# Reordering of the ScalarE, VectorE and TensorE streams through the embedding, attention, router and first expert tiles, with the filler matmuls moved

A Trainium2 kernel in raw Bass, reviewed for correctness before it was run.

## The reference

~~~python
import numpy as np
import jax
import jax.numpy as jnp
def _softmax(x, axis=-1):
    return jax.nn.softmax(x, axis=axis)
def _gelu(x):
    return jax.nn.gelu(x, approximate=True)
def _silu(x):
    return jax.nn.silu(x)
def _sigmoid(x):
    return jax.nn.sigmoid(x)
def _layernorm(x, axis=-1, eps=1e-05):
    m = jnp.mean(x, axis=axis, keepdims=True)
    v = jnp.var(x, axis=axis, keepdims=True)
    return (x - m) / jnp.sqrt(v + eps)
def _scatter_add(tgt, idx, src, axis=0):
    return tgt.at[idx].add(src)
def _segment_sum(src, seg, n):
    return jax.ops.segment_sum(src, seg, n)
kernel_name = 'mk_vit_tower_d1_tok_img1024_r4_a7ff59'
def setup_inputs(seed: int=0):
    np.random.seed(seed)
    _w = jnp.asarray
    def _rec_inputs():
        import jax
        import jax.numpy as jnp
        _rk = jax.random.key(seed)
        x = -0.000222058 + 0.999998 * jax.random.normal(jax.random.fold_in(_rk, 1), (64, 3, 64, 64), jnp.float32)
        return x
    x = _rec_inputs()
    def _L0_tok_setup():
        import jax, jax.numpy as jnp
        import numpy as np
        P = 16
        C = 3
        D = 256
        def _patchify(x, p):
            B, Cc, H, W = x.shape
            gh, gw = (H // p, W // p)
            x = x.reshape(B, Cc, gh, p, gw, p)
            x = x.transpose(0, 2, 4, 1, 3, 5)
            return x.reshape(B, gh * gw, Cc * p * p)
        key = jax.random.key(seed)
        k1, k2, k3, k4, k5 = jax.random.split(key, 5)
        patch_dim = C * P * P
        s1 = 1.0 / np.sqrt(patch_dim)
        s2 = 1.0 / np.sqrt(D)
        return {'x': jax.random.normal(k1, (32, C, 128, 128), dtype=jnp.float32), 'W1': jax.random.uniform(k2, (patch_dim, D), jnp.float32, -s1, s1), 'b1': jax.random.uniform(k3, (D,), jnp.float32, -s1, s1), 'W2': jax.random.uniform(k4, (D, D), jnp.float32, -s2, s2), 'b2': jax.random.uniform(k5, (D,), jnp.float32, -s2, s2)}
    _L0_tok_all = _L0_tok_setup()
    _L0_tok_in = {k: v for k, v in _L0_tok_all.items() if k in ('W1', 'b1', 'W2', 'b2')}
    del _L0_tok_all
    def _L0_attn_setup():
        import jax, jax.numpy as jnp
        import numpy as np
        import math
        B_SZ, L, D, S = (4, 1024, 256, 64)
        def _blelloch_exclusive_scan(a, b):
            def combine(p, q):
                pa, pb = p
                qa, qb = q
                return (pa * qa, pa * qb + pb)
            _, b_inc = jax.lax.associative_scan(combine, (a, b), axis=1)
            return jnp.concatenate([jnp.zeros_like(b_inc[:, :1]), b_inc[:, :-1]], axis=1)
        key = jax.random.key(seed)
        k0, k1, k2, k3 = jax.random.split(key, 4)
        x = jax.random.normal(k0, (B_SZ, L, D), dtype=jnp.float32)
        B_w = jax.random.normal(k1, (S, D), dtype=jnp.float32) * (1.0 / math.sqrt(D))
        C_w = jax.random.normal(k2, (D, S), dtype=jnp.float32) * (1.0 / math.sqrt(S))
        gate_w = jax.random.normal(k3, (D, D), dtype=jnp.float32) * (1.0 / math.sqrt(D))
        gate_b = jnp.zeros((D,), dtype=jnp.float32)
        log_decay = jnp.full((D,), math.log(0.9), dtype=jnp.float32)
        return {'x': x, 'B_w': B_w, 'C_w': C_w, 'gate_w': gate_w, 'gate_b': gate_b, 'log_decay': log_decay}
    _L0_attn_all = _L0_attn_setup()
    _L0_attn_in = {k: v for k, v in _L0_attn_all.items() if k in ('B_w', 'C_w', 'gate_w', 'gate_b', 'log_decay')}
    del _L0_attn_all
    def _L0_ffn_setup():
        import jax, jax.numpy as jnp
        import numpy as np
        key = jax.random.key(seed)
        ks = jax.random.split(key, 6)
        B, L, D, E = (4, 512, 256, 4)
        H = 4 * D
        x = jax.random.normal(ks[0], (B, L, D), dtype=jnp.float32)
        rW1 = jax.random.normal(ks[1], (D, 2 * D), dtype=jnp.float32) * (2.0 / D) ** 0.5
        rb1 = jnp.zeros((2 * D,), dtype=jnp.float32)
        rW2 = jax.random.normal(ks[2], (2 * D, E), dtype=jnp.float32) * (2.0 / (2 * D)) ** 0.5
        rb2 = jnp.zeros((E,), dtype=jnp.float32)
        We1 = jax.random.normal(ks[3], (E, D, H), dtype=jnp.float32) * (2.0 / D) ** 0.5
        be1 = jnp.zeros((E, H), dtype=jnp.float32)
        We2 = jax.random.normal(ks[4], (E, H, D), dtype=jnp.float32) * (2.0 / H) ** 0.5
        be2 = jnp.zeros((E, D), dtype=jnp.float32)
        return {'x': x, 'rW1': rW1, 'rb1': rb1, 'rW2': rW2, 'rb2': rb2, 'We1': We1, 'be1': be1, 'We2': We2, 'be2': be2}
    _L0_ffn_all = _L0_ffn_setup()
    _L0_ffn_in = {k: v for k, v in _L0_ffn_all.items() if k in ('rW1', 'rb1', 'rW2', 'rb2', 'We1', 'be1', 'We2', 'be2')}
    del _L0_ffn_all
    return {'x': x, 'L0_tok_W1': _L0_tok_in['W1'], 'L0_tok_b1': _L0_tok_in['b1'], 'L0_tok_W2': _L0_tok_in['W2'], 'L0_tok_b2': _L0_tok_in['b2'], 'L0_attn_B_w': _L0_attn_in['B_w'], 'L0_attn_C_w': _L0_attn_in['C_w'], 'L0_attn_gate_w': _L0_attn_in['gate_w'], 'L0_attn_gate_b': _L0_attn_in['gate_b'], 'L0_attn_log_decay': _L0_attn_in['log_decay'], 'L0_ffn_rW1': _L0_ffn_in['rW1'], 'L0_ffn_rb1': _L0_ffn_in['rb1'], 'L0_ffn_rW2': _L0_ffn_in['rW2'], 'L0_ffn_rb2': _L0_ffn_in['rb2'], 'L0_ffn_We1': _L0_ffn_in['We1'], 'L0_ffn_be1': _L0_ffn_in['be1'], 'L0_ffn_We2': _L0_ffn_in['We2'], 'L0_ffn_be2': _L0_ffn_in['be2']}
def reference(x, L0_tok_W1, L0_tok_b1, L0_tok_W2, L0_tok_b2, L0_attn_B_w, L0_attn_C_w, L0_attn_gate_w, L0_attn_gate_b, L0_attn_log_decay, L0_ffn_rW1, L0_ffn_rb1, L0_ffn_rW2, L0_ffn_rb2, L0_ffn_We1, L0_ffn_be1, L0_ffn_We2, L0_ffn_be2):
    import jax
    import jax.numpy as jnp
    def _L0_tok_ref(x, W1, b1, W2, b2):
        import jax, jax.numpy as jnp
        import numpy as np
        P = 16
        C = 3
        D = 256
        def _patchify(x, p):
            B, Cc, H, W = x.shape
            gh, gw = (H // p, W // p)
            x = x.reshape(B, Cc, gh, p, gw, p)
            x = x.transpose(0, 2, 4, 1, 3, 5)
            return x.reshape(B, gh * gw, Cc * p * p)
        patches = _patchify(x, P)
        h = jax.nn.silu(jnp.einsum('blk,kd->bld', patches, W1) + b1)
        return jnp.einsum('bld,de->ble', h, W2) + b2
    def _L0_attn_ref(x, B_w, C_w, gate_w, gate_b, log_decay):
        import jax, jax.numpy as jnp
        import numpy as np
        import math
        B_SZ, L, D, S = (4, 1024, 256, 64)
        def _blelloch_exclusive_scan(a, b):
            def combine(p, q):
                pa, pb = p
                qa, qb = q
                return (pa * qa, pa * qb + pb)
            _, b_inc = jax.lax.associative_scan(combine, (a, b), axis=1)
            return jnp.concatenate([jnp.zeros_like(b_inc[:, :1]), b_inc[:, :-1]], axis=1)
        Bu = jnp.einsum('bld,sd->bls', x, B_w)
        Bu_proj = jnp.einsum('bls,ds->bld', Bu, C_w)
        decay = jax.nn.sigmoid(log_decay)
        a = jnp.broadcast_to(decay, Bu_proj.shape)
        h = _blelloch_exclusive_scan(a, Bu_proj)
        gate = jax.nn.sigmoid(jnp.einsum('bld,ed->ble', x, gate_w) + gate_b)
        return gate * h
    def _L0_ffn_ref(x, rW1, rb1, rW2, rb2, We1, be1, We2, be2):
        import jax, jax.numpy as jnp
        import numpy as np
        E = We1.shape[0]
        top_k = min(2, E)
        rh = jax.nn.gelu(x @ rW1 + rb1, approximate=False)
        router_logits = rh @ rW2 + rb2
        router_probs = jax.nn.softmax(router_logits, axis=-1)
        expert_weights, expert_indices = jax.lax.top_k(router_probs, top_k)
        one_hot = jax.nn.one_hot(expert_indices, E, dtype=x.dtype)
        token_mask = one_hot.sum(axis=2)
        combine_w = (one_hot * expert_weights[..., None]).sum(axis=2)
        out = jnp.zeros_like(x)
        for e in range(E):
            xi = x * token_mask[..., e:e + 1]
            h = jax.nn.gelu(xi @ We1[e] + be1[e], approximate=False)
            yo = h @ We2[e] + be2[e]
            out = out + yo * combine_w[..., e:e + 1]
        return out
    h = _L0_tok_ref(x, L0_tok_W1, L0_tok_b1, L0_tok_W2, L0_tok_b2)
    h = h + _L0_attn_ref(_layernorm(h, axis=-1), L0_attn_B_w, L0_attn_C_w, L0_attn_gate_w, L0_attn_gate_b, L0_attn_log_decay)
    h = h + _L0_ffn_ref(_layernorm(h, axis=-1), L0_ffn_rW1, L0_ffn_rb1, L0_ffn_rW2, L0_ffn_rb2, L0_ffn_We1, L0_ffn_be1, L0_ffn_We2, L0_ffn_be2)
    return h
_drawn_inputs = setup_inputs
def setup_inputs(seed=0):
    import zlib
    import numpy as np
    out = dict(_drawn_inputs(seed))
    spreads = {'L0_attn_gate_b': (0.0, 0.1),
     'L0_attn_log_decay': (-0.10536051541566849, 0.2),
     'L0_ffn_rb1': (0.0, 0.1),
     'L0_ffn_rb2': (0.0, 0.1),
     'L0_ffn_be1': (0.0, 0.1),
     'L0_ffn_be2': (0.0, 0.1)}
    factors = {}
    for name, (base, spread) in spreads.items():
        noise = np.random.default_rng([zlib.crc32(name.encode()), seed]).standard_normal(out[name].shape)
        drawn = base * np.exp(spread * noise) if base else spread * noise
        out[name] = jnp.asarray(drawn.astype(out[name].dtype))
    for name, factor in factors.items():
        out[name] = (out[name] * factor).astype(out[name].dtype)
    return out
~~~

## The kernel before

This version passed the check below.

Parts that the change does not touch are left out, as marked.

~~~python
import concourse.bass as bass
from concourse import mybir
TOKENS, D, KP, S, R, E, HID = 1024, 256, 768, 64, 512, 4, 1024
SEQ = 16
P = 128
G = TOKENS // P
HT = TOKENS // 2
DC, KC, RC, HC = D // P, KP // P, R // P, HID // P
TOPK = 2
NT = (TOPK * TOKENS + E * (P - 1)) // P
TILE_BITS = P.bit_length() - 1
NTP = NT + 1
EPS = 1e-5
C_IDENT, C_IOTA, C_TRI, C_ONES = 0, 128, 256, 384
C_IOTA20 = 512
C_THR8 = C_IOTA20 + NTP
C_TOK1 = C_THR8 + G
C_PAD = C_TOK1 + G
C_ORDER = C_PAD + 1
C_RESET = C_ORDER + E * 2 * E
C_NEGHALF = C_RESET + E * G
C_COLS = C_NEGHALF + G
V_B1, V_GB, V_LD, V_RB1, V_RW2 = 0, DC, 2 * DC, 3 * DC, 3 * DC + RC
V_COLS = V_RW2 + RC * E
def tower(nc, xT, w1, w2, b2, bw, cw, gw, rw1, rb2, we1, be1, we2, be2, vecs, consts, out):
    f32, f32r, i32 = mybir.dt.float32, mybir.dt.float32r, mybir.dt.int32
    ALU = mybir.AluOpType
    ACT = mybir.ActivationFunctionType
    AX = mybir.AxisListType
    BASE = 16512
    KB = 1024
    def place(name, shape, at, dt=f32):
        return nc.alloc_sbuf_tensor_at(name, [P] + shape, dt, offset=BASE + int(at * KB))
    w1e_hi = place("w1e_hi", [E, DC, HID], 0, f32r)
    w1e_raw = place("w1e_raw", [E, DC, HID], 32)
# ... lines 36 to 38 left out
    w2e_lo = place("w2e_lo", [E, HC, D], 96, f32r)
    x_hi = place("x_hi", [KC, TOKENS], 64, f32r)
    w1_hi = place("w1_hi", [KC, D], 88, f32r)
    x_raw = place("x_raw", [KC, TOKENS], 96)
    x_lo = place("x_lo", [KC, TOKENS], 96, f32r)
    w1_raw = place("w1_raw", [KC, D], 120)
    w1_lo = place("w1_lo", [KC, D], 120, f32r)
    bu_hi = place("bu_hi", [TOKENS], 72, f32r)
    bu_lo = place("bu_lo", [TOKENS], 76, f32r)
# ... lines 48 to 71 left out
    slot_w = place("slot_w", [NTP], 152.53125)
    rw1_hi = place("rw1_hi", [DC, R], 152.75, f32r)
    rw1_raw = place("rw1_raw", [DC, R], 156.75)
    rw1_lo = place("rw1_lo", [DC, R], 156.75, f32r)
    gw_hi = place("gw_hi", [DC, D], 160.75, f32r)
    gw_raw = place("gw_raw", [DC, D], 162.75)
# ... lines 78 to 90 left out
    h1_lo = place("h1_lo", [DC, TOKENS], 195.75, f32r)
    xT_hi = place("xT_hi", [DC, TOKENS], 187.75, f32r)
    xT_lo = place("xT_lo", [DC, TOKENS], 195.75, f32r)
    zero = place("zero", [D], 205.75)
    unused = place("unused", [1], 207.5)
    CH = 168.75
# ... lines 97 to 106 left out
    RT = 152.75
# ... lines 108 to 137 left out
    xn_rows = nc.dram_tensor("xn_rows", [TOKENS, D], f32, kind="Internal").ap()
    bank = [nc.alloc_psum_tensor(f"bank{i}", [P, 512], f32) for i in range(8)]
    def sem(name):
        return nc.alloc_semaphore(name)
    x_in = [sem(f"x_in{n}") for n in range(2 * KC)]
    vec_in, w2_in, cst_in, mid_in, be_in = sem("vec_in"), sem("w2_in"), sem("cst_in"), sem("mid_in"), sem("be_in")
    w1e_in = [sem(f"w1e_in{e}") for e in range(E)]
# ... lines 145 to 152 left out
    xn_v_ok, xn_a_ok, rw1_ok = sem("xn_v_ok"), sem("xn_a_ok"), sem("rw1_ok")
    xnT_done, xT_hi_ok, xT_ok = sem("xnT_done"), sem("xT_hi_ok"), sem("xT_ok")
    bu_done, bu_hi_ok, bu_ok = sem("bu_done"), sem("bu_hi_ok"), sem("bu_ok")
    gate_done, gate_ok, decay_ok = sem("gate_done"), sem("gate_ok"), sem("decay_ok")
# ... lines 157 to 169 left out
    ident = cst[:, C_IDENT:C_IDENT + P]
    def half(k):
        return slice(k * HT, (k + 1) * HT)
    def rows(g):
# ... lines 174 to 176 left out
    RB = (4, 5, 1)
    FULL = range(4, 18)
    with nc.Block() as block:
        @block.sync
        def _(sp):
            for k in range(KC):
                sp.dma_start(x_raw[:, k, half(0)], xT[k, :, half(0)]).then_inc(x_in[k], 16)
                sp.dma_start(w1_raw[:, k, :], w1[k * P:(k + 1) * P, :]).then_inc(x_in[k], 16)
            sp.dma_start(w2_raw[:, :, :], w2.rearrange("(c p) n -> p c n", p=P)).then_inc(w2_in, 16)
            for k in range(KC):
                sp.dma_start(x_raw[:, k, half(1)], xT[k, :, half(1)]).then_inc(x_in[KC + k], 16)
            sp.dma_start(b2_bc[:, :], b2.partition_broadcast(P)).then_inc(cst_in, 16)
            sp.dma_start(cst[:, :], consts[:, :]).then_inc(cst_in, 16)
# ... lines 190 to 203 left out
            for k in range(2):
                gs = slice(4 * k, 4 * k + 4)
                sp.wait_ge(h2_ok, 2 * (k + 1))
                sp.dma_start(out[half(k), :].rearrange("(g p) n -> p g n", p=P), h[:, gs, :]).then_inc(h2_stored, 16)
                sp.wait_ge(xn_v_ok, 4 + 2 * (k + 1))
                sp.wait_ge(xn_a_ok, 4 + 2 * (k + 1))
                sp.dma_start(xn_rows[half(k), :].rearrange("(g p) n -> p g n", p=P), xn[:, gs, :]).then_inc(xn_stored, 16)
            sp.wait_ge(rh_used, 2 * RC)
            sp.dma_start(be1_bc[:, :, :], be1.partition_broadcast(P)).then_inc(be_in, 16)
        @block.gpsimd
        def _(pool):
# ... lines 215 to 230 left out
            pool.wait_ge(wsm_hi_ok, 6)
            nc.gpsimd.tensor_tensor(rw1_lo[:, :, :], rw1_raw[:, :, :], bf(rw1_hi[:, :, :]), ALU.subtract).then_inc(rw1_ok, 1)
            w1e_low(0, 0)
            inverse_deviation(1)
# ... lines 235 to 284 left out
        def _(act):
            def hi_part(dst, src, done):
                nc.scalar.activation(dst, src, ACT.Copy).then_inc(done, 1)
            act.dma_start(vec[:, :], vecs[:, :]).then_inc(vec_in, 16)
            def table(fn):
                nc.scalar.activation(unused[:, :], vec[:, 0:1], fn)
            def x_high(hf, k):
                n = hf * KC + k
                act.wait_ge(x_in[n], 32 if hf == 0 else 16)
                if hf == 0:
                    nc.scalar.activation(w1_hi[:, k, :], w1_raw[:, k, :], ACT.Copy)
                hi_part(x_hi[:, k, half(hf)], x_raw[:, k, half(hf)], x_hi_ok)
            def silu(k, oc):
                act.wait_ge(embed_done, k * DC + oc + 1)
                b = bank[k * DC + oc]
                nc.scalar.activation(h1_raw[:, oc, half(k)], b[:, :], ACT.Silu, bias=vec[:, V_B1 + oc:V_B1 + oc + 1])
                nc.scalar.activation(h1_hi[:, oc, half(k)], b[:, :], ACT.Silu,
                                     bias=vec[:, V_B1 + oc:V_B1 + oc + 1]).then_inc(silu_done, 1)
            def w1e_high(e, c):
                act.wait_ge(w1e_in[e], 16)
                hi_part(w1e_hi[:, e, c], w1e_raw[:, e, c], w1e_hi_ok)
            def w2e_high(e, part):
                s = slice(4 * part, 4 * part + 4)
                act.wait_ge(w2e_in[e], 16)
                hi_part(w2e_hi[:, e, s], w2e_raw[:, e, s], w2e_hi_ok)
            def normalise(n):
                act.wait_ge(shift_ok, n + 1)
                for g in range(4 * (n % 2) + 2, 4 * (n % 2) + 4):
                    nc.scalar.activation(xn[:, g, :], h[:, g, :], ACT.Identity, bias=shift[:, g:g + 1],
                                         scale=rstd[:, g:g + 1]).then_inc(xn_a_ok, 1)
            def xT_high(n):
                for c in range(DC):
                    act.wait_ge(xnT_done, n * DC + c + 1)
                    hi_part(xT_hi[:, c, half(n % 2)], bank[(n % 2) * DC + c][:, :], xT_hi_ok)
            def bu_high(k):
                act.wait_ge(bu_done, k + 1)
                hi_part(bu_hi[:, half(k)], bank[2 * k][:, :], bu_hi_ok)
            def gates(k, oc):
                act.wait_ge(gate_done, k * DC + oc + 1)
                nc.scalar.activation(gate[:, oc, half(k)], bank[4 + 2 * k + oc][:, :], ACT.Sigmoid,
                                     bias=vec[:, V_GB + oc:V_GB + oc + 1]).then_inc(gate_ok, 1)
            def router(n):
                rc = n % RC
                act.wait_ge(router_done, n + 1)
                if n >= 4:
                    act.wait_ge(rh_used, n - 3)
                for dst in (rh_raw, rh_hi):
                    ins = nc.scalar.activation(dst[:, n % 4, :], bank[RB[n % 3]][:, :], ACT.Gelu,
                                               bias=vec[:, V_RB1 + rc:V_RB1 + rc + 1])
                ins.then_inc(rh_hi_ok, 1)
            act.wait_ge(vec_in, 16)
            nc.scalar.activation(decay[:, :], vec[:, V_LD:V_LD + DC], ACT.Sigmoid).then_inc(decay_ok, 1)
            for k in range(KC):
                x_high(0, k)
            table(ACT.Silu)
            x_high(1, 0)
            act.wait_ge(w2_in, 16)
            hi_part(w2_hi[:, :, :], w2_raw[:, :, :], wsm_hi_ok)
            x_high(1, 1)
            x_high(1, 2)
            x_high(1, 3)
            silu(0, 0)
            silu(0, 1)
            x_high(1, 4)
            x_high(1, 5)
            act.wait_ge(mid_in, 96)
            hi_part(bw_st[:, :, 0:S], bw_raw[:, :, :], wsm_hi_ok)
            hi_part(gw_hi[:, :, :], gw_raw[:, :, :], wsm_hi_ok)
            hi_part(cw_hi[:, :], cw_raw[:, :], wsm_hi_ok)
            act.wait_ge(rw2_ok, 1)
            hi_part(rw2_st[:, :, 0:E], vec[:, V_RW2:V_RW2 + RC * E].rearrange("p (c e) -> p c e", e=E), wsm_hi_ok)
            hi_part(rw1_hi[:, :, :], rw1_raw[:, :, :], wsm_hi_ok)
            silu(1, 0)
            silu(1, 1)
            normalise(0)
            xT_high(0)
            table(ACT.Sigmoid)
            w1e_high(0, 0)
            bu_high(0)
            w1e_high(0, 1)
            gates(0, 0)
            gates(0, 1)
            w1e_high(1, 0)
            normalise(1)
            xT_high(1)
            w1e_high(1, 1)
            bu_high(1)
            w1e_high(2, 0)
            gates(1, 0)
            w1e_high(2, 1)
            gates(1, 1)
            table(ACT.Gelu)
            w1e_high(3, 0)
            normalise(2)
            w1e_high(3, 1)
            xT_high(2)
            w2e_high(0, 0)
            w2e_high(0, 1)
            w2e_high(1, 0)
            router(0)
            router(1)
            normalise(3)
            router(2)
            xT_high(3)
            router(3)
            w2e_high(1, 1)
            router(4)
            router(5)
            act.wait_ge(rh_used, RC)
            nc.scalar.activation(logitsT[0:2 * E, half(0)], bank[0][0:2 * E, :], ACT.Copy).then_inc(logitsT_ok, 1)
            router(6)
            router(7)
            act.wait_ge(rh_used, 2 * RC)
            nc.scalar.activation(logitsT[0:2 * E, half(1)], bank[2][0:2 * E, :], ACT.Copy).then_inc(logitsT_ok, 1)
            act.wait_ge(shifted_ok, 2)
            nc.scalar.activation(ex[:, :, :], lg[:, :, :], ACT.Exp).then_inc(exp_ok, 1)
            table(ACT.Gelu)
            act.wait_ge(attn_ok, 2 * DC)
            for e in (2, 3):
                w2e_high(e, 0)
# ... lines 405 to 408 left out
            def gelu(j, par, first):
                for n in range(2):
                    act.wait_ge(hT_done, 2 * j + n + 1)
                    if not first and n == 0:
                        act.wait_ge(down_done, j - 1)
                    src = bank[6 + n][:, :].rearrange("p (c t) -> p c t", t=P)
# ... lines 415 to 422 left out
            def step(i, par, lo=True):
                if lo or i + 1 < NT:
                    xg_high(i + 1, 1 - par)
                gelu(i - 1, 1 - par, False)
                weigh(i - 2, par, False)
            xg_high(0, 0)
            xg_high(1, 1)
# ... lines 430 to 434 left out
            xg_high(4, 0)
            gelu(2, 0, False)
            weigh(1, 1, True)
            with act.Fori(FULL.start, FULL.stop, 2) as i:
                step(i, 0)
                step(i + 1, 1)
            for i in range(FULL.stop, NT + 2):
                if i - 1 < NT:
                    gelu(i - 1, (i - 1) % 2, False)
                weigh(i - 2, i % 2, False)
        @block.vector
        def _(dve):
            steps = [0]
            V = nc.vector
            def then(ins):
                steps[0] += 1
                ins.then_inc(dve_step, 1)
                dve.wait_ge(dve_step, steps[0])
            def lo_part(dst, src, hi, done):
                V.tensor_tensor(dst, src, bf(hi), ALU.subtract).then_inc(done, 1)
            V.memset(zero[:, :], 0.0).then_inc(zero_ok, 1)
            then(V.memset(carry[:, :], 1.0))
# ... lines 457 to 459 left out
            def x_low(hf, k):
                dve.wait_ge(x_hi_ok, hf * KC + k + 1)
                if hf == 0:
                    V.tensor_tensor(w1_lo[:, k, :], w1_raw[:, k, :], bf(w1_hi[:, k, :]), ALU.subtract)
                lo_part(x_lo[:, k, half(hf)], x_raw[:, k, half(hf)], x_hi[:, k, half(hf)], x_ok)
            def h1_low(k):
                for oc in range(DC):
                    dve.wait_ge(silu_done, k * DC + oc + 1)
                    lo_part(h1_lo[:, oc, half(k)], h1_raw[:, oc, half(k)], h1_hi[:, oc, half(k)], h1_ok)
            def normalise(n, meanwhile=None):
                k = n % 2
                gs = range(4 * k, 4 * k + 4)
# ... lines 472 to 484 left out
                for g in gs[0:2]:
                    V.tensor_scalar(xn[:, g, :], h[:, g, :], mv[:, g, 0:1], rstd[:, g:g + 1], ALU.subtract,
                                    ALU.mult).then_inc(xn_v_ok, 1)
            def xT_low(n):
                k = n % 2
                for c in range(DC):
                    dve.wait_ge(xT_hi_ok, n * DC + c + 1)
                    lo_part(xT_lo[:, c, half(k)], bank[k * DC + c][:, :], xT_hi[:, c, half(k)], xT_ok)
            def embedded(k):
                for g in range(4 * k, 4 * k + 4):
                    dve.wait_ge(tok_done, g + 1)
                    V.tensor_tensor(h[:, g, :], bank[4 + g % 4][:, 0:D], b2_bc[:, :], ALU.add).then_inc(h_ok, 1)
                dve.wait_ge(h_ok, 4 * (k + 1))
            def bu_low(k):
                dve.wait_ge(bu_hi_ok, k + 1)
                lo_part(bu_lo[:, half(k)], bank[2 * k][:, :], bu_hi[:, half(k)], bu_ok)
            def attend_sum(k, oc):
                n = k * DC + oc
                dve.wait_ge(c_done, n + 1)
                sv = scan_out[:, oc, half(k)].rearrange("p (b t) -> p b t", t=SEQ)
                then(V.tensor_tensor(sv, bank[2 * k + 1 - oc][:, :].rearrange("p (b t) -> p b t", t=SEQ),
                                     powers[:, oc, :].unsqueeze(1).broadcast_to([P, HT // SEQ, SEQ]), ALU.mult))
                then(V.tensor_tensor_scan(scan_out[:, oc, half(k)], carry[:, :], scan_out[:, oc, half(k)], 0.0,
                                          ALU.mult, ALU.add))
            def attend_gate(k, oc):
                n = k * DC + oc
                gv = gate[:, oc, half(k)].rearrange("p (b t) -> p b t", t=SEQ)
                sv = scan_out[:, oc, half(k)].rearrange("p (b t) -> p b t", t=SEQ)
                dve.wait_ge(gate_ok, n + 1)
                V.tensor_tensor(gv[:, :, 1:SEQ], gv[:, :, 1:SEQ], sv[:, :, 0:SEQ - 1], ALU.mult)
                V.memset(gv[:, :, 0:1], 0.0).then_inc(attn_ok, 1)
            def attend(k, oc):
                attend_sum(k, oc)
                attend_gate(k, oc)
            def residual(k):
                for b in range(2 * k, 2 * k + 2):
                    dve.wait_ge(attnT_done, b + 1)
                    pair = h[:, 2 * b:2 * b + 2, :].rearrange("p g n -> p (g n)")
                    V.tensor_tensor(pair, bank[4 + b][:, :], pair, ALU.add).then_inc(h2_ok, 1)
                dve.wait_ge(h2_ok, 2 * (k + 1))
            def rh_low(n):
                dve.wait_ge(rh_hi_ok, n + 1)
                lo_part(rh_lo[:, n % 4, :], rh_raw[:, n % 4, :], rh_hi[:, n % 4, :], rh_ok)
            for k in range(KC):
                x_low(0, k)
            dve.wait_ge(decay_ok, 1)
            for c in range(DC):
                V.tensor_tensor_scan(powers[:, c, 1:SEQ], decay[:, c:c + 1].broadcast_to([P, SEQ - 1]),
                                     carry[:, 1:2].broadcast_to([P, SEQ - 1]), 1.0, ALU.mult, ALU.mult)
            x_low(1, 0)
            dve.wait_ge(wsm_hi_ok, 1)
            lo_part(w2_lo[:, :, :], w2_raw[:, :, :], w2_hi[:, :, :], wsm_ok)
            x_low(1, 1)
            x_low(1, 2)
            x_low(1, 3)
            h1_low(0)
            x_low(1, 4)
            x_low(1, 5)
            dve.wait_ge(cst_in, 32)
            for a in range(2):
                V.tensor_copy(vals[:, a * G:(a + 1) * G, 0], cst[:, C_TOK1:C_TOK1 + G])
            embedded(0)
            normalise(0)
            dve.wait_ge(wsm_hi_ok, 5)
            lo_part(rw2_st[:, :, E:2 * E], vec[:, V_RW2:V_RW2 + RC * E].rearrange("p (c e) -> p c e", e=E),
                    rw2_st[:, :, 0:E], wsm_ok)
            lo_part(bw_st[:, :, S:2 * S], bw_raw[:, :, :], bw_st[:, :, 0:S], wsm_ok)
            lo_part(gw_lo[:, :, :], gw_raw[:, :, :], gw_hi[:, :, :], wsm_ok)
            lo_part(cw_lo[:, :], cw_raw[:, :], cw_hi[:, :], wsm_ok)
            h1_low(1)
            xT_low(0)
            embedded(1)
            normalise(1, lambda: bu_low(0))
            attend(0, 0)
            xT_low(1)
            attend(0, 1)
            bu_low(1)
            residual(0)
            normalise(2, lambda: attend_sum(1, 0))
            attend_gate(1, 0)
            attend(1, 1)
            xT_low(2)
            residual(1)
            normalise(3)
            rh_low(0)
            rh_low(1)
            xT_low(3)
            rh_low(2)
            for n in range(3, 2 * RC):
                rh_low(n)
            def mark(ins):
                steps[0] += 1
                ins.then_inc(dve_step, 1)
                return steps[0]
            def up(ap, n):
                return ap.unsqueeze(2).broadcast_to([P, ap.shape[1], n])
            def lead(ap, n):
                return ap.unsqueeze(1).broadcast_to([P, n, ap.shape[1]])
            def ge(ap):
                return ap.rearrange("p e g -> p g e")
            flat = lambda t: t[:, :, :].rearrange("p e g -> p (e g)")
            def choose(k):
                s = slice(4 * k, 4 * k + 4)
                n = 4
                dve.wait_ge(logits_done, k + 1)
                parts = bank[6 + k][:, 0:G * 2 * E].rearrange("p (g e) -> p g e", e=2 * E)[:, s]
                then(V.tensor_tensor(lg[:, s, :], parts[:, :, 0:E], lead(rb2_bc[:, :], n), ALU.add))
                then(V.tensor_tensor(lg[:, s, :], parts[:, :, E:2 * E], lg[:, s, :], ALU.add))
                pj = lg[:, s, :].unsqueeze(2).broadcast_to([P, n, E, E])
                pe_ = lg[:, s, :].unsqueeze(3).broadcast_to([P, n, E, E])
# ... lines 595 to 648 left out
            dve.wait_ge(dve_step, w_ready)
            w_high = mark(V.tensor_copy(vals[:, :, 1].bitcast(f32r), w2f))
            dve.wait_ge(dve_step, w_high)
            V.tensor_tensor(vals[:, :, 2], w2f, vals[:, :, 1], ALU.subtract).then_inc(vals_ok, 1)
            dve.wait_ge(dve_step, laned)
            iota = cst[:, C_IOTA:C_IOTA + P]
            for q in range(4):
                s = slice(q * G // 2, (q + 1) * G // 2)
                V.tensor_tensor(oh_lo[:, s, :], lead(iota, G // 2), up(lo2[:, s], P), ALU.is_equal).then_inc(onehot_ok, 1)
            then(V.tensor_tensor(reach[:, :, :], up(cst[:, C_IOTA20:C_IOTA20 + NTP], E - 1),
                                 lead(tstart[:, 1:E], NTP), ALU.is_ge))
            then(V.tensor_reduce(e_f[:, :], reach[:, :, :], AX.X, ALU.add))
            V.tensor_copy(e_of_tile[:, :], e_f[:, :]).then_inc(emap_ok, 1)
            dve.wait_ge(table_done, 1)
            then(V.tensor_copy(tab[:, :, :], bank[0][:, 0:3 * NTP].rearrange("p (k j) -> p k j", k=3)))
            V.tensor_scalar(gather_idx[:, :], tab[:, 0, :], -1.0, 0.0, ALU.add, ALU.max).then_inc(idx_ok, 1)
            V.tensor_tensor(slot_w[:, :], tab[:, 1, :], tab[:, 2, :], ALU.add)
            then(V.tensor_scalar(padz[:, :], tab[:, 0, :], 0.0, cst[:, C_PAD:C_PAD + 1], ALU.is_equal, ALU.mult))
            V.scalar_tensor_tensor(scatter_idx[:, :], tab[:, 0, :], -1.0, padz[:, :], ALU.add,
                                   ALU.add).then_inc(idx_ok, 1)
            for part in range(2):
                s = slice(4 * part, 4 * part + 4)
                dve.wait_ge(w2e_hi_ok, 2 * (E - 1) + part + 1)
                V.tensor_tensor(w2e_lo[:, E - 1, s], w2e_raw[:, E - 1, s], bf(w2e_hi[:, E - 1, s]),
                                ALU.subtract).then_inc(w2e_last_ok, 1)
            dve.wait_ge(be_in, 32)
            dve.wait_ge(emap_ok, 1)
            def evacuate(i, par, first):
                e = dve.value_load(e_of_tile[0:1, bass.ds(i, 1)], min_val=0, max_val=E - 1)
                for n in range(2):
                    dve.wait_ge(up_done, 2 * i + n + 1)
                    if not first:
                        dve.wait_ge(hT_done, 2 * i - 3 + n)
                    V.tensor_tensor(hpre[:, par, n * 512:(n + 1) * 512], bank[4 + n][:, :],
                                    be1_bc[:, bass.ds(e, 1), n * 512:(n + 1) * 512].squeeze(1), ALU.add).then_inc(hpre_ok, 1)
            def xg_low(j, par):
                dve.wait_ge(xg_hi_ok, j + 1)
                lo_part(xg_lo[:, par], bank[3][:, 0:D].rearrange("p (c t) -> p c t", c=DC), xg_hi[:, par], xg_ok)
            def split(j, par):
                for n in range(2):
                    dve.wait_ge(gelu_ok, 2 * j + n + 1)
                    s = slice(4 * n, 4 * n + 4)
                    lo_part(hT_lo[:, par, s], hT_raw[:, par, s], hT_hi[:, par, s], hT_ok)
            def result(j, par, first):
                e = dve.value_load(e_of_tile[0:1, bass.ds(j, 1)], min_val=0, max_val=E - 1)
                dve.wait_ge(down_done, j + 1)
                if not first:
                    dve.wait_ge(yw_ok, j - 1)
                V.tensor_tensor(y[:, par, :], bank[par][:, 0:D],
                                be2_bc[:, bass.ds(e, 1), :].squeeze(1), ALU.add).then_inc(y_ok, 1)
            def step(i, par):
                evacuate(i, par, False)
                xg_low(i + 1, 1 - par)
                split(i - 1, 1 - par)
                result(i - 2, par, False)
            xg_low(0, 0)
            for i in range(4):
                evacuate(i, i % 2, i < 2)
                xg_low(i + 1, (i + 1) % 2)
                if i >= 1:
                    split(i - 1, (i - 1) % 2)
                if i >= 2:
                    result(i - 2, i % 2, i - 2 < 2)
            with dve.Fori(FULL.start, FULL.stop, 2) as i:
                step(i, 0)
                step(i + 1, 1)
            for i in range(FULL.stop, NT + 2):
                if i < NT:
                    evacuate(i, i % 2, False)
                if i - 1 < NT:
                    split(i - 1, (i - 1) % 2)
                result(i - 2, i % 2, False)
        @block.tensor
        def _(pe):
            T = nc.tensor
            def three(dst, st_hi, st_lo, mv_hi, mv_lo, first, last):
                T.matmul(dst, st_hi, mv_hi, start=first, stop=False)
                T.matmul(dst, st_hi, mv_lo, start=False, stop=False)
                return T.matmul(dst, st_lo, mv_hi, start=False, stop=last)
            def keep_warm(count, b=7):
                z = zero[:, :].bitcast(mybir.dt.bfloat16)
                for _ in range(count):
                    T.matmul(bank[b][:, :], z[:, 0:P], z, start=True, stop=True)
            def embed(hf, k):
                x = slice(hf * HT, (hf + 1) * HT)
                pe.wait_ge(x_hi_ok, hf * KC + k + 1)
                for oc in range(DC):
                    T.matmul(bank[hf * DC + oc][:, :], w1_hi[:, k, oc * P:(oc + 1) * P], x_hi[:, k, x], start=k == 0,
                             stop=False)
                pe.wait_ge(x_ok, hf * KC + k + 1)
                for oc in range(DC):
                    o = slice(oc * P, (oc + 1) * P)
                    T.matmul(bank[hf * DC + oc][:, :], w1_hi[:, k, o], x_lo[:, k, x], start=False, stop=False)
                    ins = T.matmul(bank[hf * DC + oc][:, :], w1_lo[:, k, o], x_hi[:, k, x], start=False,
                                   stop=k == KC - 1)
                    if k == KC - 1:
                        ins.then_inc(embed_done, 1)
            def second_layer(k):
                for g in range(4 * k, 4 * k + 4):
                    pe.wait_ge(h1_ok, DC * (k + 1))
                    if g >= 4:
                        pe.wait_ge(h_ok, g - 3)
                    for c in range(DC):
                        ins = three(bank[4 + g % 4][:, 0:D], h1_hi[:, c, rows(g)], h1_lo[:, c, rows(g)],
                                    w2_hi[:, c, :], w2_lo[:, c, :], c == 0, c == DC - 1)
                    ins.then_inc(tok_done, 1)
            def transpose_xn(n):
                k = n % 2
                for c in range(DC):
                    for g in range(4 * k, 4 * k + 4):
                        if g % 4 < 2:
                            pe.wait_ge(xn_v_ok, 2 * n + g % 4 + 1)
                        else:
                            pe.wait_ge(xn_a_ok, 2 * n + g % 4 - 1)
                        ins = T.transpose(bank[k * DC + c][:, rows(g % 4)], xn[:, g, c * P:(c + 1) * P], ident)
                    ins.then_inc(xnT_done, 1)
            def b_proj(k):
                pe.wait_ge(xT_ok, DC * (k + 1))
                dst = bank[2 * k][:, :]
                for c in range(DC):
                    T.matmul(dst, bw_st[:, c, :], xT_hi[:, c, half(k)], start=c == 0, stop=False)
                    ins = T.matmul(dst, bw_st[:, c, :], xT_lo[:, c, half(k)], start=False, stop=c == DC - 1)
                ins.then_inc(bu_done, 1)
            def gate_proj(k, oc):
                o = slice(oc * P, (oc + 1) * P)
                pe.wait_ge(h_ok, 5 + 2 * k + oc)
                for c in range(DC):
                    ins = three(bank[4 + 2 * k + oc][:, :], gw_hi[:, c, o], gw_lo[:, c, o],
                                xT_hi[:, c, half(k)], xT_lo[:, c, half(k)], c == 0, c == DC - 1)
                ins.then_inc(gate_done, 1)
            def c_proj(k):
                pe.wait_ge(bu_ok, k + 1)
                for oc in range(DC):
                    o = slice(oc * P, (oc + 1) * P)
                    three(bank[2 * k + 1 - oc][:, :], cw_hi[:, o], cw_lo[:, o], bu_hi[:, half(k)], bu_lo[:, half(k)],
                          True, True).then_inc(c_done, 1)
            def turn_back(k):
                pe.wait_ge(attn_ok, DC * (k + 1))
                for g in range(4 * k, 4 * k + 4):
                    for c in range(DC):
                        ins = T.transpose(bank[4 + g // 2][:, (g % 2) * D + c * P:(g % 2) * D + (c + 1) * P],
                                          gate[:, c, rows(g)], ident)
                    if g % 2 == 1:
                        ins.then_inc(attnT_done, 1)
            def logits(n):
                k, rc = divmod(n, RC)
                pe.wait_ge(rh_ok, n + 1)
                T.matmul(bank[2 * k][:, :], rw2_st[:, rc, :], rh_hi[:, n % 4, :], start=rc == 0, stop=False)
                T.matmul(bank[2 * k][:, :], rw2_st[:, rc, :], rh_lo[:, n % 4, :], start=False,
                         stop=rc == RC - 1).then_inc(rh_used, 1)
            def router(n):
                k, rc = divmod(n, RC)
                pe.wait_ge(xT_ok, 2 * DC + DC * (k + 1))
                if n >= 3:
                    pe.wait_ge(rh_hi_ok, n - 2)
                o = slice(rc * P, (rc + 1) * P)
                for c in range(DC):
                    ins = three(bank[RB[n % 3]][:, :], rw1_hi[:, c, o], rw1_lo[:, c, o],
                                xT_hi[:, c, half(k)], xT_lo[:, c, half(k)], c == 0, c == DC - 1)
                ins.then_inc(router_done, 1)
            def turn_logits(k):
                pe.wait_ge(logitsT_ok, k + 1)
                pe.wait_ge(h2_ok, G // 2)
                for g in range(4 * k, 4 * k + 4):
                    ins = T.transpose(bank[6 + k][:, g * 2 * E:(g + 1) * 2 * E], logitsT[0:2 * E, rows(g)],
                                      cst[0:2 * E, C_IDENT:C_IDENT + 2 * E])
                ins.then_inc(logits_done, 1)
            pe.wait_ge(zero_ok, 1)
            keep_warm(10)
            for k in range(KC):
                embed(0, k)
            for k in range(3):
                embed(1, k)
            pe.wait_ge(wsm_ok, 1)
            second_layer(0)
            for k in range(3, KC):
                embed(1, k)
            pe.wait_ge(cst_in, 32)
            transpose_xn(0)
            second_layer(1)
            pe.wait_ge(wsm_ok, 5)
            b_proj(0)
            gate_proj(0, 0)
            gate_proj(0, 1)
            c_proj(0)
            keep_warm(3, 6)
            transpose_xn(1)
            keep_warm(3, 6)
            b_proj(1)
            gate_proj(1, 0)
            turn_back(0)
            gate_proj(1, 1)
            c_proj(1)
            keep_warm(8, 0)
            transpose_xn(2)
            keep_warm(8, 4)
            turn_back(1)
            pe.wait_ge(rw1_ok, 1)
            router(0)
            router(1)
            router(2)
            router(3)
            transpose_xn(3)
            logits(0)
            logits(1)
            logits(2)
            router(4)
            logits(3)
            router(5)
            logits(4)
            router(6)
            turn_logits(0)
            logits(5)
            router(7)
            logits(6)
            logits(7)
            turn_logits(1)
            pe.wait_ge(mask_ok, 1)
            T.matmul(bank[3][:, 0:E], cst[:, C_TRI:C_TRI + P], incl[:, :, G - 1], start=True, stop=True)
            T.matmul(bank[3][:, E:2 * E], cst[:, C_ONES:C_ONES + P], incl[:, :, G - 1], start=True,
                     stop=True).then_inc(counts_done, 1)
            keep_warm(16)
            for a in range(2 * G):
                pe.wait_ge(onehot_ok, 2 * a // G + 1)
# ... lines 873 to 875 left out
            ins.then_inc(table_done, 1)
            keep_warm(18)
            def turn_in(j, par, count):
                pe.wait_ge(gathered[par], 16 * count)
                if not isinstance(j, int) or j >= 1:
                    pe.wait_ge(xg_ok, j)
                for c in range(DC):
                    ins = T.transpose(bank[3][:, c * P:(c + 1) * P], xg[:, par, c * P:(c + 1) * P], ident)
                ins.then_inc(xgT_done, 1)
            def up_proj(i, par, first):
                e = pe.value_load(e_of_tile[0:1, bass.ds(i, 1)], min_val=0, max_val=E - 1)
                pe.wait_ge(xg_ok, i + 1)
                for n in range(2):
# ... lines 889 to 891 left out
                    for c in range(DC):
                        w_hi = w1e_hi[:, bass.ds(e, 1), c, hs].squeeze(1)
                        w_lo = w1e_lo[:, bass.ds(e, 1), c, hs].squeeze(1)
                        ins = three(bank[4 + n][:, :], xg_hi[:, par, c, :], xg_lo[:, par, c, :], w_hi, w_lo,
                                    c == 0, c == DC - 1)
                    ins.then_inc(up_done, 1)
                    if first and n == 0:
                        turn_in(1, 1, 1)
            def turn(j, par, first):
# ... lines 901 to 908 left out
            def down_proj(j, par, first):
# ... lines 910 to 912 left out
                for hc in range(HC):
# ... lines 914 to 916 left out
                    w_lo = w2e_lo[:, bass.ds(e, 1), hc, :].squeeze(1)
                    ins = three(bank[par][:, 0:D], hT_hi[:, par, hc, :], hT_lo[:, par, hc, :], w_hi, w_lo,
                                hc == 0, hc == HC - 1)
                ins.then_inc(down_done, 1)
# ... lines 921 to 934 left out
            with pe.Fori(FULL.start // 2, FULL.stop // 2) as m:
                for par in range(2):
                    i = 2 * m + par
                    up_proj(i, par, False)
                    turn_in(i + 1, 1 - par, m + 1 + par)
                    turn(i - 1, 1 - par, False)
                    down_proj(i - 2, par, False)
            for i in range(FULL.stop, NT + 2):
                if i < NT:
                    up_proj(i, i % 2, False)
                if i - 1 < NT:
                    turn(i - 1, (i - 1) % 2, False)
                down_proj(i - 2, i % 2, False)
def kernel(**inputs):
    import numpy as np
# ... lines 950 to 953 left out
    gh = 4
    xT = a["x"].reshape(64, 3, gh, 16, gh, 16).transpose(1, 3, 5, 0, 2, 4).reshape(KC, P, TOKENS)
    def cols(v):
        return v.reshape(-1, P).T
# ... lines 958 to 972 left out
    arrays = {k: np.ascontiguousarray(v) for k, v in arrays.items()}
    nc = bacc.Bacc("TRN2", target_bir_lowering=False, num_devices=1)
    aps = {k: nc.dram_tensor(f"in_{k}", v.shape, mb.dt.from_np(v.dtype), kind="ExternalInput").ap()
           for k, v in arrays.items()}
    out = nc.dram_tensor("out_rows", (TOKENS + P, D), mb.dt.float32, kind="ExternalOutput").ap()
# ... lines 978 to 981 left out
~~~

## The change

The change shortens stalls in the front half of the kernel. Both halves of the embedding and second layer now run back to back on TensorE, the second half's normalise and transpose are pulled ahead of the first half's attention, and filler matmuls keep the array clock warm around the first transpose. The router and `b_proj` issue the products that need only the high part first, so in the router TensorE can start before VectorE has finished the low part. In the expert loop, the low split of tile 1 moves between the two halves of tile 0's evacuation.

~~~diff
--- before.py
+++ after.py
@@ -359,15 +359,15 @@
             normalise(0)
             xT_high(0)
             table(ACT.Sigmoid)
             w1e_high(0, 0)
+            normalise(1)
             bu_high(0)
             w1e_high(0, 1)
             gates(0, 0)
+            xT_high(1)
             gates(0, 1)
             w1e_high(1, 0)
-            normalise(1)
-            xT_high(1)
             w1e_high(1, 1)
             bu_high(1)
             w1e_high(2, 0)
             gates(1, 0)
@@ -542,22 +542,22 @@
             x_low(1, 5)
             dve.wait_ge(cst_in, 32)
             for a in range(2):
                 V.tensor_copy(vals[:, a * G:(a + 1) * G, 0], cst[:, C_TOK1:C_TOK1 + G])
-            embedded(0)
-            normalise(0)
             dve.wait_ge(wsm_hi_ok, 5)
             lo_part(rw2_st[:, :, E:2 * E], vec[:, V_RW2:V_RW2 + RC * E].rearrange("p (c e) -> p c e", e=E),
                     rw2_st[:, :, 0:E], wsm_ok)
             lo_part(bw_st[:, :, S:2 * S], bw_raw[:, :, :], bw_st[:, :, 0:S], wsm_ok)
             lo_part(gw_lo[:, :, :], gw_raw[:, :, :], gw_hi[:, :, :], wsm_ok)
             lo_part(cw_lo[:, :], cw_raw[:, :], cw_hi[:, :], wsm_ok)
+            embedded(0)
             h1_low(1)
-            xT_low(0)
+            normalise(0)
             embedded(1)
-            normalise(1, lambda: bu_low(0))
+            normalise(1, lambda: xT_low(0))
+            bu_low(0)
+            xT_low(1)
             attend(0, 0)
-            xT_low(1)
             attend(0, 1)
             bu_low(1)
             residual(0)
             normalise(2, lambda: attend_sum(1, 0))
@@ -680,8 +680,10 @@
                     if not first:
                         dve.wait_ge(hT_done, 2 * i - 3 + n)
                     V.tensor_tensor(hpre[:, par, n * 512:(n + 1) * 512], bank[4 + n][:, :],
                                     be1_bc[:, bass.ds(e, 1), n * 512:(n + 1) * 512].squeeze(1), ALU.add).then_inc(hpre_ok, 1)
+                    if isinstance(i, int) and i == 0 and n == 0:
+                        xg_low(1, 1)
             def xg_low(j, par):
                 dve.wait_ge(xg_hi_ok, j + 1)
                 lo_part(xg_lo[:, par], bank[3][:, 0:D].rearrange("p (c t) -> p c t", c=DC), xg_hi[:, par], xg_ok)
             def split(j, par):
@@ -703,9 +705,10 @@
                 result(i - 2, par, False)
             xg_low(0, 0)
             for i in range(4):
                 evacuate(i, i % 2, i < 2)
-                xg_low(i + 1, (i + 1) % 2)
+                if i >= 1:
+                    xg_low(i + 1, (i + 1) % 2)
                 if i >= 1:
                     split(i - 1, (i - 1) % 2)
                 if i >= 2:
                     result(i - 2, i % 2, i - 2 < 2)
@@ -766,8 +769,9 @@
                 pe.wait_ge(xT_ok, DC * (k + 1))
                 dst = bank[2 * k][:, :]
                 for c in range(DC):
                     T.matmul(dst, bw_st[:, c, :], xT_hi[:, c, half(k)], start=c == 0, stop=False)
+                for c in range(DC):
                     ins = T.matmul(dst, bw_st[:, c, :], xT_lo[:, c, half(k)], start=False, stop=c == DC - 1)
                 ins.then_inc(bu_done, 1)
             def gate_proj(k, oc):
                 o = slice(oc * P, (oc + 1) * P)
@@ -797,15 +801,19 @@
                 T.matmul(bank[2 * k][:, :], rw2_st[:, rc, :], rh_lo[:, n % 4, :], start=False,
                          stop=rc == RC - 1).then_inc(rh_used, 1)
             def router(n):
                 k, rc = divmod(n, RC)
-                pe.wait_ge(xT_ok, 2 * DC + DC * (k + 1))
+                pe.wait_ge(xT_hi_ok, 2 * DC + DC * (k + 1))
                 if n >= 3:
                     pe.wait_ge(rh_hi_ok, n - 2)
                 o = slice(rc * P, (rc + 1) * P)
+                dst = bank[RB[n % 3]][:, :]
                 for c in range(DC):
-                    ins = three(bank[RB[n % 3]][:, :], rw1_hi[:, c, o], rw1_lo[:, c, o],
-                                xT_hi[:, c, half(k)], xT_lo[:, c, half(k)], c == 0, c == DC - 1)
+                    T.matmul(dst, rw1_hi[:, c, o], xT_hi[:, c, half(k)], start=c == 0, stop=False)
+                    T.matmul(dst, rw1_lo[:, c, o], xT_hi[:, c, half(k)], start=False, stop=False)
+                pe.wait_ge(xT_ok, 2 * DC + DC * (k + 1))
+                for c in range(DC):
+                    ins = T.matmul(dst, rw1_hi[:, c, o], xT_lo[:, c, half(k)], start=False, stop=c == DC - 1)
                 ins.then_inc(router_done, 1)
             def turn_logits(k):
                 pe.wait_ge(logitsT_ok, k + 1)
                 pe.wait_ge(h2_ok, G // 2)
@@ -816,25 +824,23 @@
             pe.wait_ge(zero_ok, 1)
             keep_warm(10)
             for k in range(KC):
                 embed(0, k)
-            for k in range(3):
+            for k in range(KC):
                 embed(1, k)
             pe.wait_ge(wsm_ok, 1)
             second_layer(0)
-            for k in range(3, KC):
-                embed(1, k)
+            second_layer(1)
             pe.wait_ge(cst_in, 32)
+            keep_warm(4, 0)
             transpose_xn(0)
-            second_layer(1)
+            keep_warm(4, 0)
             pe.wait_ge(wsm_ok, 5)
             b_proj(0)
             gate_proj(0, 0)
             gate_proj(0, 1)
+            transpose_xn(1)
             c_proj(0)
-            keep_warm(3, 6)
-            transpose_xn(1)
-            keep_warm(3, 6)
             b_proj(1)
             gate_proj(1, 0)
             turn_back(0)
             gate_proj(1, 1)
~~~

## The check

The check is the build for the chip, then a run in the instruction-level simulator with its race detector on. The run must end, and the outputs must be finite and agree with the reference within bounds. The ways it can end:

A. it passes
B. a data race: two accesses to the same memory (SBUF, PSUM or DRAM) that nothing orders, a PSUM bank conflict among them
C. a semaphore race: a wait that different increments can meet, or an increment or clear that is not ordered with a wait and can change what the wait sees
D. deadlock or hang: instructions wait on each other for ever, whether the build finds the cycle, the simulator stops, or the run times out
E. NaN or inf turns up in an output or on the way
F. wrong values: finite, but they differ from the reference by more than the check allows
G. a read of memory that was never written or still holds another tile's data, or an access out of bounds
H. the build refuses the kernel: no space, an operand or instruction that the hardware rules do not allow, or a check of the builder such as low-precision accumulation
I. the chip stops the program with an error

## The review, before the run

**Filler matmuls around `transpose_xn(0)` (least trusted).** The new TensorE order is `keep_warm(4, 0)`, `transpose_xn(0)`, `keep_warm(4, 0)`, `pe.wait_ge(wsm_ok, 5)`, `b_proj(0)`. `keep_warm(count, b)` writes all 512 columns of `bank[b]` with a zero product and `start=True`.

The first call is safe. Bank 0 held `embed(0, k)` for oc 0, and `second_layer(0)` waited `h1_ok >= 2`. That value follows `silu_done >= 2`, so both `silu(0, 0)` reads are over.

The second call is not. With n=0, k=0, `transpose_xn` writes `bank[k * DC + c]`, which is banks 0 and 1. Bank 0 has two later readers:
- ScalarE `xT_high(0)` reads it after `act.wait_ge(xnT_done, 1)`.
- VectorE `xT_low(0)` reads it after `dve.wait_ge(xT_hi_ok, 1)`.

Between the last transpose and the second `keep_warm(4, 0)` TensorE waits on nothing. The first wait that covers those reads is `pe.wait_ge(xT_ok, DC * (k + 1))` inside `b_proj(0)`, which comes after the filler. `wsm_ok` also comes after it and says nothing about bank 0.

On timing, `xnT_done` reaches 1 after the c=0 transposes. TensorE then has only four 128-column transposes before it starts zeroing bank 0, while the ScalarE copy covers 512 columns. The accesses overlap or come very close.

VectorE reads later still, so it would see zeros and store `xT_lo = 0 - xT_hi` for chunk 0. The high and low parts would then cancel, and the values would be wrong as well. The Trainium skill's PSUM page also says that a TensorE write and a ScalarE read of one bank and quadrant at the same time is a collision. The old fillers around `transpose_xn(1)` used bank 6, while that transpose wrote banks 2 and 3. The surviving `keep_warm(8, 4)` after `transpose_xn(2)` likewise avoids banks 0 and 1.

**Other banks.**
- `second_layer(1)` reuses banks 4–7 behind `h_ok >= g - 3`, which `embedded(0)` supplies: safe.
- `transpose_xn(1)` writes banks 2 and 3 after `h1_ok >= 4`, hence after `silu_done >= 4`: safe.
- `c_proj(0)` writes banks 1 and 0 after `bu_ok >= 1` and `xT_ok >= 2`: safe.
- `router(0)` now starts bank 4 on `xT_hi_ok >= 6`. Bank 4's last reader, `residual(0)`, precedes the `xn` that `transpose_xn(2)` waited for: safe.
- `router(2)` writes bank 1, which `xT_low(2)` reads. `router(0)` already waited `xT_ok >= 6` earlier on TensorE: safe.
- `b_proj` and `router` still open one group with `start=c == 0` and close it on the last matmul.

**Deadlock.**
- VectorE now waits `wsm_hi_ok >= 5` before `embedded(0)`. ScalarE reaches that after `silu(0, 1)`, which needs `embed_done`, `x_in`, `mid_in` and `rw2_ok`: no visible cycle.
- ScalarE `normalise(1)` needs `shift_ok >= 2`. VectorE's `meanwhile` there is `xT_low(0)`, which needs `xT_high(0)`, and that comes earlier on ScalarE.
- Pool runs `w1e_low(0, 0)` before `inverse_deviation(1)`. `w1e_high(0, 0)` still precedes `normalise(1)`.
- `xT_high(1)` follows `gates(0, 0)`, and TensorE runs both gate projections before `transpose_xn(1)`: consistent.

**Expert start.** `xg_low(1, 1)` runs once, inside `evacuate(0, ...)` after n=0, and the loop skips it for i=0. `xg_ok` therefore still counts one per tile. `turn_in(1, 1, 1)` is issued after the n=0 half of `up_proj`, so the wait can be met.

**Aliases.** `xT_lo` shares offset 195.75 with `h1_lo`. Running `second_layer(1)` earlier only makes that reuse safer. No new shapes, dtypes or uninitialised reads appear.

The unordered write to bank 0 should be reported first as a race. Wrong values would be the result if it went unreported.

A 3%, B 88%, C 1%, D 2%, E 0.5%, F 4%, G 0.5%, H 0.5%, I 0.5%

Forecast: B

## The result

The version failed with a data race.

~~~text
PsumBankConflict: PSUM bank conflict (core 0): Activation READ(bank0) and the earlier PE WRITE(bank0) both use PSUM bank 0, partitions 0-31, and nothing orders them: the earlier instruction is PE instruction #146 and engine Activation is only synchronized with PE instructions through #138. Two engines may not access one 2048-byte PSUM bank within the same 32-partition quadrant at the same time, reads included and whether or not their bytes overlap (here partitions 0-127 on PE and 0-127 on Activation): the bank is one single-ported RAM per partition and the hardware does not arbitrate. On trn2 the NEFF runs to completion and NRT reports TRAINIUM_NC_ERROR_TYPE_PSUM_COLLISION (NRT_EXEC_COMPLETED_WITH_ERR, code 1004), a colliding read can return corrupted data and a colliding Activation or DVE write is mostly dropped; measured for every pairing of a PE write, an Activation read or write and a DVE read or write in one block, clean across quadrants and across banks. Order the two with a semaphore wait, or put them on different banks. (neuron-cc's scheduler fences such pairs, in a pass concourse does not run; Tile serializes the accesses to each PSUM bank.)
Prior Instruction I-1653 :  PE Matmult out=[dt.float32@bank0_set:[[512, 128], [1, 512]]] in=[dt.bfloat16@zero_109_set:[[512, 128], [1, 512]], dt.bfloat16@zero_109_set:[[512, 128], [1, 128]]] start_tensor_calc=True stop_tensor_calc=True tile_size=(128, 128) tile_position=(0, 0) 
Current Instruction I-500 : ACT Activation wait:S[xnT_done]>=1 out=[dt.float32r@xT_hi_107_set:[[2048, 128], [1, 512]]] in=[dt.float32@bank0_set:[[512, 128], [1, 512]], 0, 1, 0] func=ActivationFunctionType.Copy  update:S[xT_hi_ok]++1
~~~

## The repair

A later version passed the same check. Against the failing version:

~~~diff
--- before.py
+++ after.py
@@ -827,19 +827,19 @@
                 embed(0, k)
             for k in range(KC):
                 embed(1, k)
             pe.wait_ge(wsm_ok, 1)
             second_layer(0)
             second_layer(1)
             pe.wait_ge(cst_in, 32)
             keep_warm(4, 0)
             transpose_xn(0)
-            keep_warm(4, 0)
+            keep_warm(4, 2)
             pe.wait_ge(wsm_ok, 5)
             b_proj(0)
             gate_proj(0, 0)
             gate_proj(0, 1)
             transpose_xn(1)
             c_proj(0)
             b_proj(1)
             gate_proj(1, 0)
             turn_back(0)
~~~

## Why

**The lines.** The TensorE stream of the failing version reads `keep_warm(4, 0)`, `transpose_xn(0)`, `keep_warm(4, 0)`, `pe.wait_ge(wsm_ok, 5)`, `b_proj(0)`. The second filler call is the fault. `transpose_xn(0)` puts its result in `bank[k * DC + c]`, which is banks 0 and 1. The filler is `T.matmul(bank[b][:, :], z[:, 0:P], z, start=True, stop=True)`, so it overwrites all 512 columns of bank 0 with zeros.

Two engines still have to read that result. ScalarE's `xT_high(0)` waits `act.wait_ge(xnT_done, n * DC + c + 1)` and copies the bank. VectorE's `xT_low(0)` then waits `dve.wait_ge(xT_hi_ok, n * DC + c + 1)` and reads it again. TensorE's first wait that covers these reads is `pe.wait_ge(xT_ok, DC * (k + 1))` in `b_proj(0)`, which comes after the filler.

**The numbers in the message.** Counting the matmuls and transposes of the new stream gives:

| Code | Count | Instructions |
|---|---|---|
| `keep_warm(10)` | 10 | 1–10 |
| twelve `embed` calls, six each | 72 | 11–82 |
| eight groups of `second_layer`, six each | 48 | 83–130 |
| first `keep_warm(4, 0)` | 4 | 131–134 |
| `transpose_xn(0)`, c=0 | 4 | 135–138 |
| `transpose_xn(0)`, c=1 | 4 | 139–142 |
| second `keep_warm(4, 0)` | 4 | 143–146 |

The increment that lifts `xnT_done` to 1 hangs on the last c=0 transpose, which is 138. The message says Activation is "only synchronized with PE instructions through #138", and its current instruction carries `wait:S[xnT_done]>=1`. The conflicting instruction, #146, is the fourth filler of the second call. Its printed operands agree: `zero_109_set` on both inputs, 512 columns, `bank0`.

So ScalarE knows only that the transposes into bank 0 are done. It has no order against the four fillers that follow, and TensorE has none against the ScalarE copy.

**The repair.** The only changed line is `keep_warm(4, 2)` in place of the second `keep_warm(4, 0)`. Bank 2 holds nothing live there. It last held the `embed(1, k)` sums for oc 0, which `silu(1, 0)` read. `second_layer(1)` on TensorE has already waited for `h1_ok` at 4, and VectorE's `h1_low(1)` raises it to that value only after `silu_done` reaches 4.

The next write of bank 2 is `transpose_xn(1)`, on TensorE itself and later in program order. This cures the fault: the fillers no longer touch data that someone still needs, and no reader of bank 2 is open.

Everything else in the change is present in the version that passed. That covers the reordered `normalise`, `xT_low` and `xT_high` calls, the split loops in `b_proj` and `router`, the moved `xg_low(1, 1)`, and the first `keep_warm(4, 0)`. None of it caused this failure.

**Not settled.** The message calls the PE write the earlier of the two, but the run stopped there and shows no values. Whether ScalarE would have copied all zeros or a mixture is not run. `xT_low(0)` on VectorE is exposed in the same way, but it was not the access reported.

## On a chip

Yes, by the code and a skill page. The Trainium skill's PSUM page says that a TensorE write and a ScalarE read at once in one bank and quadrant raise a collision error and that the read mostly returns wrong data. Without an overlap in time, fillers that land first still destroy the transposed rows before they are read; none of this was run on a chip.

## The review in hindsight

The review was right, and the deciding step was asking what TensorE waits on between the last transpose and the second filler: "Between the last transpose and the second `keep_warm(4, 0)` TensorE waits on nothing." It named the bank, both readers and the later `xT_ok` wait, and it cleared the first filler call separately, which the repair kept.

One detail was stated too firmly. The review said VectorE "would see zeros and store `xT_lo = 0 - xT_hi`", which assumes that the fillers land before the VectorE read and that no collision disturbs it; the run stopped before that read. The message places the fourth filler before the ScalarE read, and in that order `xT_hi` could itself be zero, which the formula also covers. The forecast did not depend on this.

## What to carry to other kernels

A filler matmul like this one is a full write of its bank, so treat it as one when it is moved or added. For the bank it names, list every engine that has yet to read the last real result, and find the wait on TensorE that covers each read before the filler. A wait that follows the filler does not help, and a semaphore raised by the producer orders the reader only up to that producer. Look for a bank whose last readers TensorE has already waited for, and check as well that no accumulation group is open in it and that no other engine has an unordered access to it.
